# A change to a kernel

A Trainium2 kernel in raw Bass. Each change is traced through the code before it is run; then its result is given, and at the end why.

## The inputs

The reference program's inputs, by name, type and shape:

~~~text
L0_attn_x: float32 [4, 512, 256]
L0_attn_wq_codes: float32 [256, 2048]
L0_attn_wq_scales: float32 [8, 2048]
L0_attn_bq: float32 [2048]
L0_attn_wk_codes: float32 [256, 2048]
L0_attn_wk_scales: float32 [8, 2048]
L0_attn_bk: float32 [2048]
L0_attn_wv_codes: float32 [256, 2048]
L0_attn_wv_scales: float32 [8, 2048]
L0_attn_bv: float32 [2048]
L0_attn_wo_codes: float32 [2048, 256]
L0_attn_wo_scales: float32 [64, 256]
L0_attn_bo: float32 [256]
L0_ffn_W: float32 [256, 256]
L0_ffn_gate_w: float32 [8, 256]
L0_ffn_A: float32 [8, 16, 256]
L0_ffn_B: float32 [8, 256, 16]
L0_c: float32 [4, 256]
L0_wmod: float32 [256, 1536]
~~~

## The kernel

This version passes the check below. Parts that the changes do not touch are left out, as marked.

~~~python
import concourse.bass as bass
from concourse import mybir
from contextlib import ExitStack
def kernel_body(
    nc: bass.Bass,
    x: bass.AP,
    wq_codes: bass.AP,
    wq_scales: bass.AP,
    bq: bass.AP,
    wk_codes: bass.AP,
    wk_scales: bass.AP,
    bk: bass.AP,
    wv_codes: bass.AP,
    wv_scales: bass.AP,
    bv: bass.AP,
    wo_codes: bass.AP,
    wo_scales: bass.AP,
    bo: bass.AP,
    ffn_w: bass.AP,
    gate_w: bass.AP,
    lora_a: bass.AP,
    lora_b: bass.AP,
# ... lines 23 to 25 left out
):
    f32 = mybir.dt.float32
    f32r = mybir.dt.float32r
    ALU = mybir.AluOpType
    ACT = mybir.ActivationFunctionType
    AX = mybir.AxisListType
    B, S, D = x.shape
    FEAT = wq_codes.shape[1]
    HD = 128
    P = 128
    PAIRS = FEAT // (2 * HD)
    PW = 2 * HD
    DC = D // P
    QT = S // P
    BLK = D // wq_scales.shape[0]
    NB = P // BLK
    SPB = 2
    SPP = SPB * B
    EXP, RANK = lora_a.shape[0], lora_a.shape[1]
    ER = EXP * RANK
    O = ffn_w.shape[0]
    LORA_ALPHA = 16.0
    EPS = 1e-5
    MODS = wmod.shape[1] // P
    SA, CA, GA, SB, CB, GB = (DC * i for i in range(6))
    NT = B * QT
    SCORE_SCALE = float(HD) ** -0.5
    assert D == 256 and S == 512 and ER == P and B == 4
    with ExitStack() as ctx:
        def sb(name, shape, dt=f32):
            return ctx.enter_context(nc.sbuf_tensor(name, shape, dt))
        def sem(name):
            return ctx.enter_context(nc.semaphore(name))
        ident = sb("ident", [P, P])
        x_nat = sb("x_nat", [P, NT, D])
        hT_hi = sb("hT_hi", [P, DC, B * S], f32r)
        hT_lo = sb("hT_lo", [P, DC, B * S], f32r)
        hT32 = sb("hT32", [P, 2, S])
# ... lines 64 to 66 left out
        w_hi = {m: sb(f"w{m}_hi", [P, 2, PW], f32r) for m in "qkvo"}
        w_lo = {m: sb(f"w{m}_lo", [P, 2, PW], f32r) for m in "qkvo"}
        stage = sb("stage", [P, 8, 2 * PW])
        def staged(i):
            return {m: stage[:, i + 2 * "qkvo".index(m)].rearrange("p (c n) -> p c n", c=2) for m in "qkvo"}
        codes, scales = staged(0), staged(1)
        w32 = scales
# ... lines 74 to 79 left out
        G = P // 32
# ... lines 81 to 94 left out
        NH = FEAT // P
        VECS = 3 * NH
        c_raw = sb("c_raw", [B * DC, P])
        vec_raw = sb("vec_raw", [VECS, P])
        vecT = sb("vecT", [P, VECS])
        bias = vecT[:, 0:3 * NH].rearrange("p (n h) -> p n h", n=3)
        bias_now = sb("bias_now", [P, 2, 2])
# ... lines 102 to 133 left out
        GROUPS = ((0, 1, 2), (3,))
        GT = 3 * QT
# ... lines 136 to 142 left out
        def bank(name):
            return ctx.enter_context(nc.psum_tensor(name, [P, S], f32))
        score_ps = [bank(f"score{i}") for i in range(QT)]
        qv_ps, ky_ps = bank("qv"), bank("ky")
        o_ps = [bank("o"), bank("y")]
# ... lines 148 to 151 left out
        ident_0, ident_ok, iota_ok, half_ok = (sem(n) for n in ("ident_0", "ident_ok", "iota_ok", "half_ok"))
        ld_c, c_tr, ld_vec, vec_tr, vec_ok, ld_wmod, ld_wmod2, ld_ffn = (
            sem(n) for n in ("ld_c", "c_tr", "ld_vec", "vec_tr", "vec_ok", "ld_wmod", "ld_wmod2", "ld_ffn"))
        ld_x_first, ld_b = sem("ld_x_first"), sem("ld_b")
        ld_x = [sem(f"ld_x{b}") for b in range(B)]
        ld_w = {m: sem(f"ld_w{m}") for m in "qkvo"}
        ld_w_first = {m: sem(f"ld_w{m}_first") for m in "qkvo"}
        c_exped, silu_step, mod_mm, mod_ok = (sem(n) for n in ("c_exped", "silu_step", "mod_mm", "mod_ok"))
        mod2_mm, guard_step, guard_ok, gate_tr, gate_ev, gate_kept, ld_ga, ld_gb = (
            sem(n) for n in ("mod2_mm", "guard_step", "guard_ok", "gate_tr", "gate_ev", "gate_kept", "ld_ga", "ld_gb"))
        bo_mm, bo_ok, bv_zero, ld_bo, bv_ok, ga_bo_ok = (sem(n) for n in ("bo_mm", "bo_ok", "bv_zero", "ld_bo", "bv_ok", "ga_bo_ok"))
        zb_ok, shift_ok, zin_ok, hb_hi = sem("zb_ok"), sem("shift_ok"), sem("zin_ok"), sem("hb_hi")
        end_tr, end_hi_ok, p_lo_dve = sem("end_tr"), sem("end_hi_ok"), sem("p_lo_dve")
# ... lines 165 to 167 left out
        bias_ok = sem("bias_ok")
        ffn_tr, ffn_ev = sem("ffn_tr"), sem("ffn_ev")
        ln_step, ln_var, ln_rstd, z_ok = (sem(n) for n in ("ln_step", "ln_var", "ln_rstd", "z_ok"))
        h_tr, h_ev, h_hi, h_lo = (sem(n) for n in ("h_tr", "h_ev", "h_hi", "h_lo"))
        w_prod = {m: sem(f"w{m}_prod") for m in "qkvo"}
        wq_scaled = sem("wq_scaled")
        w_hi_ok = {m: sem(f"w{m}_hi_ok") for m in "qkvo"}
        w_ok = {m: sem(f"w{m}_ok") for m in "qkvo"}
# ... lines 176 to 188 left out
        gate_dram = nc.dram_tensor("gate_rows", (B, 2, D), f32, kind="Internal").ap()
        mod_cols = wmod.rearrange("(c p) n -> p c n", p=P)
        CODES = dict(q=wq_codes, k=wk_codes, v=wv_codes, o=wo_codes)
        SCALES = dict(q=wq_scales, k=wk_scales, v=wv_scales, o=wo_scales)
        LDW = 16 * 3
        LDW_FIRST = 16 * 5
        INPUT_AT = {1: 2, 3: 3}
        INPUT_BANKS = {0: score_ps[2:4], 1: o_ps, 2: o_ps, 3: (o_ps[0], ky_ps)}
        def batch_of(s):
            return (s % SPP) // SPB
        def tokens(b):
            return slice(b * S, (b + 1) * S)
        def ag_view(u):
            return (qv_ps, ky_ps)[u][:, 0:2 * (ER + EXP)].rearrange("p (t n) -> p t n", t=2)
        def hwT_bank(b):
            return qv_ps
        MOVED = 16 * G * G
        def landed(p, s):
            return MOVED * (SPP // 2) * p + MOVED * (s // 2 + 1)
        def flat(v):
            return v.rearrange("p i k q -> p (i k q)")
        def turned(par, kt):
            return pT32[:, par, :, :, kt, :].rearrange("p a i q -> p i a q")
        def load_weights(queue, m, p):
            if m == "o":
                rows = CODES[m].rearrange("(h p) d -> p h d", p=P)
                queue.dma_start(codes[m][:, :, :], rows[:, bass.ds(2 * p, 2), :]).then_inc(ld_w[m], 16)
                for j in range(2):
                    start = 2 * NB * D * p + j * NB * D
                    src = bass.AP(SCALES[m].tensor, start, [[D, NB], [0, BLK], [1, D]])
                    queue.dma_start(scales[m][:, j], src).then_inc(ld_w[m], 16)
                return
            cols = CODES[m].rearrange("(c p) f -> p c f", p=P)
            queue.dma_start(codes[m][:, :, :], cols[:, :, bass.ds(PW * p, PW)]).then_inc(ld_w[m], 16)
            for c in range(DC):
                start = PW * p + c * NB * FEAT
                src = bass.AP(SCALES[m].tensor, start, [[FEAT, NB], [0, BLK], [1, PW]])
                queue.dma_start(scales[m][:, c], src).then_inc(ld_w[m], 16)
        def load_first(queue, m):
            if m == "o":
                rows = CODES[m].rearrange("(h p) d -> p h d", p=P)[:, 0:2]
                at, row, half = [BLK * a for a in range(NB)], D, NB * D
            else:
                rows = CODES[m].rearrange("(c p) f -> p c f", p=P)[:, :, 0:PW]
                at, row, half = [BLK * a for a in range(NB)], FEAT, NB * FEAT
            queue.dma_start(codes[m][:, :, :], rows).then_inc(ld_w_first[m], 16)
            for a in range(NB):
                src = bass.AP(SCALES[m].tensor, a * row, [[0, BLK], [half, 2], [1, PW]])
                queue.dma_start(scales[m][at[a]:at[a] + BLK], src).then_inc(ld_w_first[m], 16)
        def split(t, kt):
            return t[:, kt].rearrange("p (i a q) -> p i a q", i=QT, a=G)
        block = ctx.enter_context(nc.Block())
        @block.sync
        def _(sp):
            sp.dma_start(c_raw[:, :], cond.rearrange("b (c p) -> (b c) p", p=P)).then_inc(ld_c, 16)
            first = x[0].rearrange("(p t) d -> p t d", p=P)
            sp.dma_start(x_nat[:, 0:2], first[:, 0:2]).then_inc(ld_x_first, 16)
            sp.dma_start(x_nat[:, 2:QT], first[:, 2:QT]).then_inc(ld_x[0], 16)
            sp.dma_start(wmod_1, mod_cols[:, :, 0:GA * P]).then_inc(ld_wmod, 16)
            def load_x(b):
                sp.dma_start(x_nat[:, b * QT:(b + 1) * QT], x[b].rearrange("(p t) d -> p t d", p=P)).then_inc(ld_x[b], 16)
            load_first(sp, "q")
            load_first(sp, "k")
            load_x(1)
            load_first(sp, "v")
            load_x(2)
            load_first(sp, "o")
            load_x(3)
            sp.dma_start(wmod_2, mod_cols[:, :, GA * P:MODS * P]).then_inc(ld_wmod2, 16)
            def pair(p, first=False, last=False):
                for s in range(SPP - 1 if last else SPP):
                    n = SPP * p + s
                    par = s % 2
                    sp.wait_ge(pB_ok, QT * (n + 1))
                    for a in range(G):
                        for g in range(G):
                            sp.dma_start(flat(pT32[32 * g:32 * (g + 1), par, a]),
                                         flat(pB[32 * a:32 * (a + 1), par, g])).then_inc(p_land[par], 16)
# ... lines 267 to 270 left out
            for i in range(2 * B):
                sp.wait_ge(res_ok, i + 1)
                rows = out[i // 2].rearrange("(p t) d -> p t d", p=P)
                sp.dma_start(rows[:, 2 * (i % 2):2 * (i % 2) + 2], x_nat[:, 2 * i:2 * i + 2]).then_inc(stored, 16)
            sp.wait_ge(stored, 16 * 2 * B)
        @block.gpsimd
        def _(pool):
# ... lines 278 to 288 left out
            def inverse_std(i):
                pool.wait_ge(ln_var, i + 1)
                if 0 < i < 2 * B - 1:
                    pool.tensor_tensor(mv[:, i % B, :, 0], mv[:, i % B, :, 0], minus_one[:, :].to_broadcast([P, QT]),
                                       ALU.mult).then_inc(neg_ok, 1)
                pool.tensor_tensor(rstd[:, i % B], var_eps[:, i % B], minus_half[:, :].to_broadcast([P, QT]),
                                   ALU.pow).then_inc(ln_rstd, 1)
                if 0 < i < 2 * B - 1:
                    pool.wait_ge(ln_rstd, i + 1)
                    pool.wait_ge(neg_ok, i)
                    pool.tensor_tensor(shift[:, i % B], rstd[:, i % B], mv[:, i % B, :, 0], ALU.mult).then_inc(shift_ok, 1)
            def product(m, p):
                if isinstance(p, int) and p == 0:
                    pool.wait_ge(ld_w_first[m], LDW_FIRST)
                else:
                    pool.wait_ge(ld_w[m], LDW * p)
                if m == "q":
                    pool.wait_ge(wq_scaled, p)
                pool.tensor_tensor(w32[m][:, :, :], codes[m][:, :, :], scales[m][:, :, :], ALU.mult).then_inc(w_prod[m], 1)
            def parts(m, p, j):
                if m == "v":
                    cut, done = (slice(None), slice(None), slice(None)), p
                elif m == "o":
                    cut, done = (slice(None), j, slice(None)), 2 * p + j
                else:
                    cut, done = (slice(None), slice(None), slice(j * HD, (j + 1) * HD)), 2 * p + j
                pool.wait_ge(w_prod[m], p + 1)
                pool.tensor_tensor(w_hi[m][cut], w32[m][cut], one[:, 0:1].to_broadcast([P, PW]) if m == "o" else ones[:, 0:1].to_broadcast([P, 2, HD if m in "qk" else PW]), ALU.mult).then_inc(w_hi_ok[m], 1)
                pool.wait_ge(w_hi_ok[m], done + 1)
                pool.tensor_tensor(w_lo[m][cut], w32[m][cut], w_hi[m][cut].bitcast(f32), ALU.subtract).then_inc(w_ok[m], 1)
            def input_lo(b):
                for c in range(DC):
                    if b < 2:
                        pool.wait_ge(h_hi, DC * b + c + 1)
                    else:
                        pool.wait_ge(hb_hi, DC * (b - 2) + c + 1)
                    pool.tensor_tensor(hT_lo[:, c, tokens(b)], hT32[:, c], hT_hi[:, c, tokens(b)].bitcast(f32),
                                       ALU.subtract).then_inc(h_lo, 1)
            def v_low(count, par, half):
                pool.wait_ge(v_hi_ok, count)
                pool.wait_ge(v_ok, count)
                pool.tensor_tensor(v_lo[:, par, 2 * half:2 * half + 2], v32[:, half],
                                   v_hi[:, par, 2 * half:2 * half + 2].bitcast(f32), ALU.subtract).then_inc(v_lo_ok, 1)
            def prob_low(n, par, kts=range(QT)):
                for kt in kts:
                    pool.wait_ge(p_hi_ok, QT * n + kt + 1)
                    pool.tensor_tensor(split(pT_lo, kt), turned(par, kt), split(pT_hi, kt).bitcast(f32),
                                       ALU.subtract).then_inc(p_lo_ok, 1)
            inverse_std(0)
            parts("q", 0, 0)
            product("k", 0)
            parts("k", 0, 0)
            parts("q", 0, 1)
            inverse_std(1)
            product("v", 0)
            parts("v", 0, 0)
            parts("k", 0, 1)
            v_low(1, 0, 0)
            def gate(b):
                pool.wait_ge(y_ok, QT * (SPP * (PAIRS - 1) + SPB * (b + 1)))
                pool.wait_ge(ld_ga, 16)
                pool.tensor_tensor(y_acc[:, b * QT:(b + 1) * QT], y_acc[:, b * QT:(b + 1) * QT],
                                   ga_row[:, b:b + 1].to_broadcast([P, QT, D]), ALU.mult).then_inc(yg_ok[b], 1)
            def add_gated_bo(b):
                pool.wait_ge(ld_ga, 16)
                pool.wait_ge(bo_ok, 1)
                if b >= 2:
                    pool.wait_ge(xb_ok[b - 2], 1)
                pool.tensor_tensor(ga_bo[:, b % 2], ga_row[:, b], bo_row[:, :], ALU.mult).then_inc(ga_bo_ok, 1)
                pool.wait_ge(ga_bo_ok, b + 1)
                pool.tensor_tensor(x_nat[:, b * QT:(b + 1) * QT], x_nat[:, b * QT:(b + 1) * QT],
                                   ga_bo[:, b % 2:b % 2 + 1].to_broadcast([P, QT, D]), ALU.add).then_inc(xb_ok[b], 1)
            def times_gb(b):
                pool.wait_ge(ffn_ev, 2)
                pool.wait_ge(ld_gb, 16)
                pool.tensor_tensor(w_gb[b], wT[:, :, :], gb_row[:, b:b + 1].to_broadcast([P, DC, O]), ALU.mult).then_inc(wg_ok[b], 1)
                pool.tensor_tensor(b_gb[b], bT[:, :], gb_row[:, b], ALU.mult).then_inc(wg_ok[b], 1)
            def pair(p, first=False, last=False):
                for s in range(SPP):
# ... lines 368 to 427 left out
            N = SPP * PAIRS
            def weighted_rows(b):
                g = (0, 0, 0, 1)[b]
                pool.wait_ge(wmat_ok, g + 1)
                rows = lora[b].rearrange("p t (e r) -> p (t e) r", e=EXP)
                weights = wmat[:, b * QT:(b + 1) * QT].rearrange("p t e -> p (t e)")
                pool.tensor_tensor(rows, rows, weights.unsqueeze(2).to_broadcast([P, QT * EXP, RANK]), ALU.mult).then_inc(hw_ok, 1)
# ... lines 435 to 438 left out
            rows = slice(2 * QT, 3 * QT)
            pool.tensor_tensor(x_nat[:, rows], y_acc[:, rows], x_nat[:, rows], ALU.add).then_inc(x1_ok, 1)
            inverse_std(B + 2)
            inverse_std(B + 3)
# ... lines 443 to 445 left out
        def _(act):
            for i, vec in enumerate((bq, bk, bv)):
                act.dma_start(vec_raw[i * NH:(i + 1) * NH, :], vec.rearrange("(h p) -> h p", p=P)).then_inc(ld_vec, 16)
            act.wait_ge(bv_zero, 1)
            act.dma_start(bv_wo[0:1], bo.rearrange("(o d) -> o d", o=1)).then_inc(ld_bo, 16)
            act.wait_ge(c_tr, 1)
            act.activation(c_exp[:, :], o_ps[0][:, 0:B * DC], ACT.Exp, scale=-1.0).then_inc(c_exped, 1)
            def scale_codes(p):
                act.wait_ge(ld_w["q"], LDW * p)
                act.wait_ge(w_prod["q"], p)
                act.activation(codes["q"][:, :, :], codes["q"][:, :, :], ACT.Copy, scale=SCORE_SCALE).then_inc(wq_scaled, 1)
            act.wait_ge(mod_mm, 1)
            act.activation(modT[:, SA:SA + DC], ky_ps[:, 0:DC * B].rearrange("p (j b) -> p j b", b=B), ACT.Copy).then_inc(mod_ok, 1)
            act.activation(modT[:, CA:CA + DC], ky_ps[:, DC * B:2 * DC * B].rearrange("p (j b) -> p j b", b=B), ACT.Copy,
                           bias=1.0).then_inc(mod_ok, 1)
            act.wait_ge(mod_ok, 2)
            def input_high(b, c, bank):
                act.wait_ge(h_tr, DC * b + c + 1)
                if b:
                    act.wait_ge(h_lo, DC * (b - 1) + c + 1)
                act.activation(hT32[:, c], bank[:, :], ACT.Identity, bias=modT[:, SA + c, b:b + 1],
                               scale=modT[:, CA + c, b:b + 1]).then_inc(h_ev, 1)
            for c in range(DC):
                input_high(0, c, score_ps[2 + c])
            act.wait_ge(vec_ok, 2)
            act.activation(bias_now[:, 0:2], bias[:, 0:2, 0:2], ACT.Copy).then_inc(bias_ok, 1)
            act.wait_ge(bias_ok, 1)
            def q_high(count, j):
                act.wait_ge(q_mm, count)
                act.activation(q_hi[:, :], qv_ps[:, :], ACT.Identity, bias=bias_now[:, 0, j:j + 1]).then_inc(q_hi_ok, 1)
            def k_high(count, j):
                act.wait_ge(k_mm, count)
                act.activation(k_hi[:, :], ky_ps[:, :], ACT.Identity, bias=bias_now[:, 1, j:j + 1]).then_inc(k_hi_ok, 1)
            def v_out(count, par, half, bank=qv_ps):
                act.wait_ge(v_mm, count)
                ps = bank[:, :].rearrange("p (t f) -> p t f", t=2)
                act.activation(v_hi[:, par, 2 * half:2 * half + 2, :], ps, ACT.Copy).then_inc(v_hi_ok, 1)
                if not (isinstance(count, int) and count <= 2):
                    act.wait_ge(v_lo_ok, count - 2)
                act.activation(v32[:, half], ps, ACT.Copy).then_inc(v_ok, 1)
            def o_high(count, bank=o_ps[0]):
                act.wait_ge(o_mm, count)
                act.activation(o_hi[:, :], bank[:, :], ACT.Copy).then_inc(o_hi_ok, 1)
            def prob_high(par, have, to=pT_hi):
                act.wait_ge(p_land[par], have)
                for kt in range(QT):
                    act.activation(split(to, kt), turned(par, kt), ACT.Copy).then_inc(p_hi_ok, 1)
            def mod_columns(first, count):
                return o_ps[1][:, first * B:(first + count) * B].rearrange("p (j b) -> p j b", b=B)
            def normalise(b, tiles):
                act.wait_ge(shift_ok, b)
                if b >= 2:
                    act.wait_ge(h_tr, DC * (b - 1))
                for t in tiles:
                    act.activation(z[:, b % 2, t], x_nat[:, b * QT + t], ACT.Identity, bias=shift[:, b, t:t + 1],
                                   scale=rstd[:, b, t:t + 1]).then_inc(zin_ok, 1)
            def input_cast(b, c):
                act.wait_ge(h_ev, DC * b + c + 1)
                act.activation(hT_hi[:, c, tokens(b)], hT32[:, c], ACT.Copy).then_inc(hb_hi, 1)
            def ffn_normalise(b):
                act.wait_ge(shift_ok, B + b)
                for t in range(QT):
                    act.activation(z_2[:, t] if b == 2 else z[:, b % 2, t], x_nat[:, b * QT + t], ACT.Identity, bias=shift[:, b, t:t + 1],
                                   scale=rstd[:, b, t:t + 1]).then_inc(zb_ok, 1)
            def ffn_input_out(b, c, bank):
                act.wait_ge(z2_tr, DC * b + (c + 1 if b else DC))
                act.activation(h2T[b][:, c], bank[:, :], ACT.Identity, bias=modT[:, SB + c, b:b + 1],
                               scale=modT[:, CB + c, b:b + 1]).then_inc(z2_ev, 1)
            def lora_out(b):
                if b == 0:
                    act.wait_ge(v_lo_ok, SPP * PAIRS)
                for u in range(2):
                    act.wait_ge(ag_mm, 2 * b + u + 1)
                    t = b * QT + 2 * u
                    act.activation(lora[b][:, 2 * u:2 * u + 2], ag_view(u)[:, :, 0:ER], ACT.Copy).then_inc(ag_ev, 1)
                    act.activation(logit[:, t:t + 2], ag_view(u)[:, :, ER:ER + EXP], ACT.Copy).then_inc(ag_ev, 1)
# ... lines 522 to 633 left out
            N = SPP * PAIRS
            def odds(g):
                act.wait_ge(margin_ok, g + 1)
                gt = QT * len(GROUPS[g])
                act.activation(top[:, 4, 0:gt], top[:, 3, 0:gt], ACT.Exp).then_inc(e2_ok, 1)
            def weighted_lora_out(b):
                act.wait_ge(hw_tr, b + 1)
                act.activation(hwT[b], hwT_bank(b)[:, :], ACT.Copy).then_inc(hwT_ok, 1)
            def ffn_input_high(b):
                for c in range(DC):
                    ffn_input_out(b, c, (qv_ps, ky_ps)[c])
# ... lines 645 to 664 left out
        def _(dve):
# ... lines 666 to 672 left out
            def link(ins):
                steps[0] += 1
                ins.then_inc(ln_step, 1)
                dve.wait_ge(ln_step, steps[0])
            def row_statistics(b, t):
                dve.bn_stats(stats[:, b, t], x_nat[:, b * QT + t]).then_inc(ln_step, 1)
                steps[0] += 1
            def variances(b):
                dve.wait_ge(ln_step, steps[0])
                for t in range(QT):
                    dve.bn_aggr(mv[:, b, t], stats[:, b, t]).then_inc(ln_step, 1)
                steps[0] += QT
                dve.wait_ge(ln_step, steps[0])
                dve.tensor_scalar(var_eps[:, b], mv[:, b, :, 1], EPS, None, ALU.add).then_inc(ln_var, 1)
            def statistics(b):
                for t in range(QT):
                    row_statistics(b, t)
                variances(b)
            def normalise(i):
                b = i % B
                dve.wait_ge(ln_rstd, i + 1)
                for t in range(QT):
                    dve.scalar_tensor_tensor(out=z[:, b % 2, t], in0=x_nat[:, b * QT + t], scalar=mv[:, b, t, 0:1],
                                             in1=rstd[:, b, t:t + 1].to_broadcast([P, D]), op0=ALU.subtract,
                                             op1=ALU.mult).then_inc(z_ok, 1)
            def input_hi(b, c):
                dve.wait_ge(h_ev, DC * b + c + 1)
                dve.tensor_copy(hT_hi[:, c, tokens(b)], hT32[:, c]).then_inc(h_hi, 1)
            def input_lo(b, c):
                dve.wait_ge(h_hi, DC * b + c + 1)
                dve.tensor_tensor(hT_lo[:, c, tokens(b)], hT32[:, c], hT_hi[:, c, tokens(b)].bitcast(f32),
                                  ALU.subtract).then_inc(h_lo, 1)
            def magnitude_guard(part):
                v = modT[:, :, :].rearrange("p (t k) b -> p t k b", t=2)[:, :, GA:GA + DC]
                tmp = [guard[:, i] for i in range(2)]
                if part == 0:
                    dve.wait_ge(mod_ok, 5)
                    dve.tensor_scalar(tmp[0], v, -1.0, None, ALU.mult).then_inc(guard_step, 1)
                elif part == 1:
                    dve.wait_ge(guard_step, 1)
                    dve.scalar_tensor_tensor(out=tmp[0], in0=tmp[0], scalar=0.25, in1=v, op0=ALU.max, op1=ALU.max).then_inc(guard_step, 1)
                elif part == 2:
                    dve.tensor_scalar(tmp[1], v, 0.0, 2.0, ALU.is_ge, ALU.mult).then_inc(guard_step, 1)
                else:
                    dve.wait_ge(guard_step, 3)
                    dve.scalar_tensor_tensor(out=v, in0=tmp[1], scalar=-1.0, in1=tmp[0], op0=ALU.add,
                                             op1=ALU.mult).then_inc(guard_ok, 1)
            for t in range(QT):
                if t % 2 == 0:
                    dve.wait_ge((ld_x_first, ld_x[0])[t // 2], 16)
                row_statistics(0, t)
            variances(0)
            normalise(0)
            dve.wait_ge(ld_w_first["q"], LDW_FIRST)
            dve.scalar_tensor_tensor(out=w32["q"][:, :, :], in0=codes["q"][:, :, :], scalar=SCORE_SCALE, in1=scales["q"][:, :, :],
                                     op0=ALU.mult, op1=ALU.mult).then_inc(w_prod["q"], 1)
            for c in range(DC):
                input_hi(0, c)
                input_lo(0, c)
            dve.wait_ge(vec_tr, 1)
            dve.tensor_copy(vecT[:, NH:VECS], o_ps[1][:, NH:VECS]).then_inc(vec_ok, 1)
            dve.tensor_scalar(vecT[:, 0:NH], o_ps[1][:, 0:NH], SCORE_SCALE, None, ALU.mult).then_inc(vec_ok, 1)
            dve.wait_ge(vec_ok, 2)
            dve.wait_ge(ld_x[1], 16)
            statistics(1)
            def q_low(count, head):
                dve.wait_ge(q_hi_ok, count)
                dve.scalar_tensor_tensor(out=q_lo[:, :], in0=qv_ps[:, :], scalar=bias[:, 0, head], in1=q_hi[:, :].bitcast(f32),
                                         op0=ALU.add, op1=ALU.subtract).then_inc(q_ok, 1)
            def k_low(count, head):
                dve.wait_ge(k_hi_ok, count)
                dve.scalar_tensor_tensor(out=k_lo[:, :], in0=ky_ps[:, :], scalar=bias[:, 1, head], in1=k_hi[:, :].bitcast(f32),
                                         op0=ALU.add, op1=ALU.subtract).then_inc(k_ok, 1)
            def o_low(count, bank=o_ps[0]):
                dve.wait_ge(o_hi_ok, count)
                dve.tensor_tensor(o_lo[:, :], bank[:, :], o_hi[:, :].bitcast(f32), ALU.subtract).then_inc(o_ok, 1)
            def bv_through_wo(p, heads=range(2)):
                dve.wait_ge(w_prod["o"], p + 1)
                for j in heads:
                    bv_j = bias[:, 2, bass.ds(2 * p + j, 1)]
                    if isinstance(p, int) and p == 0 and j == 0:
                        dve.wait_ge(ld_bo, 16)
                    else:
                        dve.wait_ge(bv_ok, 2 * p + j)
                    dve.scalar_tensor_tensor(out=bv_wo, in0=w32["o"][:, j], scalar=bv_j, in1=bv_wo,
                                             op0=ALU.mult, op1=ALU.add).then_inc(bv_ok, 1)
            def y_view(t, banks):
                return banks[t // 2][:, (t % 2) * D:(t % 2 + 1) * D]
            def y_add(n, b, ring, fresh, banks=y_ps):
                dve.wait_ge(inv_ok, n + 1)
                for t in range(QT):
                    if t % 2 == 0:
                        dve.wait_ge(y_mm, DC * n + t // 2 + 1)
                    rows = y_acc[:, b * QT + t]
                    if fresh:
                        dve.tensor_scalar(rows, y_view(t, banks), inv_sum[:, ring, t:t + 1], None, ALU.mult).then_inc(y_ok, 1)
                    else:
                        dve.scalar_tensor_tensor(out=rows, in0=y_view(t, banks), scalar=inv_sum[:, ring, t:t + 1], in1=rows,
                                                 op0=ALU.mult, op1=ALU.add).then_inc(y_ok, 1)
            q_low(1, slice(0, 1))
            k_low(1, slice(0, 1))
            def head_slice(p, s):
                if s < 0:
                    h = 2 * p + s
                elif s >= SPP:
                    h = 2 * p + 2
                else:
                    h = 2 * p + s % 2
                return bass.ds(h, 1)
            def gate(b):
                dve.wait_ge(ld_ga, 16)
                dve.wait_ge(y_ok, QT * (SPP * (PAIRS - 1) + SPB * (b + 1)))
                dve.tensor_tensor(y_acc[:, b * QT:(b + 1) * QT], y_acc[:, b * QT:(b + 1) * QT],
                                  ga_row[:, b:b + 1].to_broadcast([P, QT, D]), ALU.mult).then_inc(yg_ok[b], 1)
            def attended(b):
                dve.wait_ge(yg_ok[b], 1)
                dve.wait_ge(xb_ok[b], 1)
                rows = slice(b * QT, (b + 1) * QT)
                dve.tensor_tensor(x_nat[:, rows], y_acc[:, rows], x_nat[:, rows], ALU.add).then_inc(x1_ok, 1)
                dve.wait_ge(x1_ok, b + 1)
            def prob_low(n, par, kts):
                for kt in kts:
                    dve.wait_ge(p_hi_ok, QT * n + kt + 1)
                    dve.tensor_tensor(split(end_lo[:, 0], kt), turned(par, kt), split(end_hi[:, 0], kt).bitcast(f32),
                                      ALU.subtract).then_inc(p_lo_dve, 1)
# ... lines 798 to 802 left out
                    def maximum(i):
                        dve.wait_ge(s_mm, QT * n + i + 1)
                        dve.tensor_reduce(neg_max[:, i:i + 1], score_ps[i][:, :], AX.X, ALU.max,
                                          negate=True).then_inc(max_ok, 1)
                    def inverse():
                        dve.wait_ge(exp_ok, QT * (n + 1))
                        dve.reciprocal(inv_sum[:, s % 4], row_sum[:, s % 2]).then_inc(inv_ok, 1)
                    def turn(i):
                        dve.wait_ge(exp_ok, QT * n + i + 1)
                        if i == 0 and not early:
                            dve.wait_ge(p_land[s % 2], landed(p, s - 2))
                        if i == QT - 1 and not early:
                            dve.wait_ge(p_lo_ok, QT * (n - 1))
                        dve.transpose(pB[:, s % 2, :, i].rearrange("p g k q -> p k g q"),
                                      prob[:, i].rearrange("p (k g q) -> p k g q", k=QT, g=G)).then_inc(pB_ok, 1)
# ... lines 818 to 871 left out
            N = SPP * PAIRS
            chained = [0]
            def chain(ins):
                chained[0] += 1
                ins.then_inc(router_step, 1)
                dve.wait_ge(router_step, chained[0])
            def wide(v):
                return v.unsqueeze(2).to_broadcast([P, v.shape[1], EXP])
# ... lines 880 to 884 left out
                def row(i):
                    return top[:, i, 0:gt]
                def first_greatest(src, most, hot):
                    chain(dve.tensor_reduce(most, src, AX.X, ALU.max))
                    chain(dve.tensor_tensor(cand_, src, wide(most), ALU.is_equal))
                    chain(dve.scalar_tensor_tensor(out=cand_, in0=cand_, scalar=-float(EXP), in1=iota_,
                                                   op0=ALU.mult, op1=ALU.add))
                    chain(dve.tensor_reduce(row(7), cand_, AX.X, ALU.min))
                    chain(dve.tensor_tensor(hot, cand_, wide(row(7)), ALU.is_equal))
# ... lines 894 to 908 left out
            def residual(b):
                for i in range(2 * b, 2 * b + 2):
                    dve.wait_ge(f_mm, i + 1)
                    dve.tensor_tensor(x_nat[:, 2 * i:2 * i + 2], f_banks[i][:, :].rearrange("p (t d) -> p t d", t=2),
                                      x_nat[:, 2 * i:2 * i + 2], ALU.add).then_inc(res_ok, 1)
            dve.wait_ge(iota_ok, EXP)
            dve.wait_ge(v_lo_ok, N)
            def end_low(kt):
                dve.wait_ge(end_hi_ok, kt + 1)
                dve.tensor_tensor(end_lo[:, 1, kt], end_ps[kt][:, :], end_hi[:, 1, kt].bitcast(f32), ALU.subtract).then_inc(p_lo_dve, 1)
# ... lines 919 to 937 left out
        def _(pe):
            def three(dst, a, b_, first, last):
                (a_hi, a_lo), (b_hi, b_lo) = a, b_
                pe.matmul(dst, a_hi, b_hi, start=first, stop=False)
                pe.matmul(dst, a_hi, b_lo, start=False, stop=False)
                return pe.matmul(dst, a_lo, b_hi, start=False, stop=last)
            pe.wait_ge(ident_ok, 1)
            pe.wait_ge(ld_c, 16)
            pe.transpose(o_ps[0][:, 0:B * DC], c_raw[:, :], ident[0:B * DC, 0:B * DC]).then_inc(c_tr, 1)
            for i in range(20):
                pe.transpose(score_ps[0][:, (i % QT) * P:(i % QT + 1) * P], ident[:, :], ident[:, :])
            pe.wait_ge(ld_wmod, 16)
            pe.wait_ge(silu_ok, 1)
            silu = c_silu[:, :].rearrange("p (b c) -> p c b", c=DC)
            for j in range(SA, GA):
                for c in range(DC):
                    ins = pe.matmul(ky_ps[:, j * B:(j + 1) * B], wmod_1[:, c, j * P:(j + 1) * P], silu[:, c],
                                    start=(c == 0), stop=(c == DC - 1))
            ins.then_inc(mod_mm, 1)
            def transpose_input(b):
                if b == 0:
                    pe.wait_ge(z_ok, QT)
                else:
                    pe.wait_ge(zin_ok, QT * b)
                banks = INPUT_BANKS[b]
                for c in range(DC):
                    for t in range(QT):
                        ins = pe.transpose(banks[c][:, t * P:(t + 1) * P], z[:, b % 2, t, c * P:(c + 1) * P], ident[:, :])
                    ins.then_inc(h_tr, 1)
            transpose_input(0)
            pe.wait_ge(ld_vec, 16 * 3)
            pe.transpose(o_ps[1][:, 0:VECS], vec_raw[:, :], ident[0:VECS, 0:VECS]).then_inc(vec_tr, 1)
            for i in range(14):
                pe.transpose(score_ps[0][:, (i % QT) * P:(i % QT + 1) * P], ident[:, :], ident[:, :])
            def project(dst, m, j, b, by_half=False):
                for c in range(DC):
                    if by_half:
                        pe.wait_ge(h_lo, c + 1)
                    cut = (slice(None), c, slice(j * HD, (j + 1) * HD))
                    ins = three(dst[:, :], (w_hi[m][cut], w_lo[m][cut]),
                                (hT_hi[:, c, tokens(b)], hT_lo[:, c, tokens(b)]), c == 0, c == DC - 1)
                return ins
            def project_v(b, half, bank=qv_ps, tiles=range(2)):
                for t in tiles:
                    first = b * S + (2 * half + t) * P
                    for c in range(DC):
                        cut = (slice(None), c, slice(first, first + P))
                        ins = three(bank[:, t * PW:(t + 1) * PW], (hT_hi[cut], hT_lo[cut]),
                                    (w_hi["v"][:, c], w_lo["v"][:, c]), c == 0, c == DC - 1)
                return ins
            pe.wait_ge(w_ok["q"], 1)
            project(qv_ps, "q", 0, 0, True).then_inc(q_mm, 1)
            pe.wait_ge(w_ok["k"], 1)
            pe.wait_ge(mod_ok, 2)
            project(ky_ps, "k", 0, 0).then_inc(k_mm, 1)
            for i in range(10):
                pe.transpose(score_ps[0][:, (i % QT) * P:(i % QT + 1) * P], ident[:, :], ident[:, :])
            def weighted(n, vpar, j):
                for kt in range(QT):
                    pe.wait_ge(p_lo_ok, QT * n + kt + 1)
                    cut = (slice(None), vpar, kt, slice(j * HD, (j + 1) * HD))
                    ins = three(o_ps[0][:, :], (v_hi[cut], v_lo[cut]), (pT_hi[:, kt], pT_lo[:, kt]), kt == 0, kt == QT - 1)
                ins.then_inc(o_mm, 1)
            def weighted_end(j, bank):
                for kt in range(QT):
                    pe.wait_ge(p_lo_dve, QT * j + kt + 1)
                    cut = (slice(None), (B - 1) % 2, kt, slice(j * HD, (j + 1) * HD))
                    ins = three(bank[:, :], (v_hi[cut], v_lo[cut]), (end_hi[:, j, kt], end_lo[:, j, kt]), kt == 0, kt == QT - 1)
                ins.then_inc(o_mm, 1)
            def end_transposes():
                pe.wait_ge(exp_ok, QT * SPP * PAIRS)
                pe.wait_ge(ag_ev, QT)
                for kt in range(QT):
                    for i in range(QT):
                        ins = pe.transpose(end_ps[kt][:, i * P:(i + 1) * P], prob[:, i, kt * P:(kt + 1) * P], ident[:, :])
                    ins.then_inc(end_tr, 1)
            def out_project(t, j, banks=y_ps):
                cut = (slice(None), slice(t * P, (t + 1) * P))
                ins = three(banks[t // 2][:, (t % 2) * D:(t % 2 + 1) * D], (o_hi[cut], o_lo[cut]),
                            (w_hi["o"][:, j], w_lo["o"][:, j]), True, True)
                if t % 2:
                    ins.then_inc(y_mm, 1)
            def modulation_columns(part):
                for j in range(2 * part, 2 * part + 2):
                    for c in range(DC):
                        ins = pe.matmul(o_ps[1][:, j * B:(j + 1) * B], wmod_2[:, c, j * P:(j + 1) * P], silu[:, c],
                                        start=(c == 0), stop=(c == DC - 1))
                return ins
            def gate_rows(bank):
                for i, m in enumerate((GA, GA + 1, GB, GB + 1)):
                    ins = pe.transpose(bank[0:B, i * P:(i + 1) * P], modT[:, m, :], ident[:, :])
                return ins
            def bo_everywhere():
                pe.wait_ge(bv_ok, 2 * PAIRS)
                pe.matmul(ky_ps[:, 0:D], one[:, 0:1].to_broadcast([P, P]), bv_wo, start=True, stop=True).then_inc(bo_mm, 1)
            def ffn_dense_weights():
                pe.wait_ge(ld_ffn, 16 * 3)
                for c in range(DC):
                    for r in range(O // P):
                        ins = pe.transpose(ky_ps[:, c * O + r * P:c * O + (r + 1) * P], w_raw[:, r, c * P:(c + 1) * P], ident[:, :])
                ins.then_inc(ffn_tr, 1)
            def ffn_router_weights():
                for c in range(DC):
                    at = c * (ER + EXP)
                    pe.transpose(ky_ps[:, at:at + ER], a_raw[:, c * P:(c + 1) * P], ident[:, :])
                    ins = pe.transpose(ky_ps[:, at + ER:at + ER + EXP], g_raw[:, c * P:(c + 1) * P], ident[0:EXP, 0:EXP])
                ins.then_inc(ffn_tr, 1)
            def ffn_lora_weights():
                pe.wait_ge(ld_b, 16 * (O // P))
                for r in range(O // P):
                    ins = pe.transpose(o_ps[0][:, r * P:(r + 1) * P], b_raw[:, r].rearrange("p e r -> p (e r)"), ident[:, :])
                ins.then_inc(ffn_tr, 1)
# ... lines 1050 to 1062 left out
            def lora_rows(b):
                pe.wait_ge(z2_ev, DC * (b + 1))
                for t in range(QT):
                    for c in range(DC):
                        ins = pe.matmul(ag_view(t // 2)[:, t % 2], h2T[b][:, c, t * P:(t + 1) * P], agT[:, c],
                                        start=(c == 0), stop=(c == DC - 1))
                    if t % 2:
                        ins.then_inc(ag_mm, 1)
            def f_tile(b, k):
                return f_banks[2 * b + k // 2][:, (k % 2) * D:(k % 2 + 1) * D]
            def dense(b, half):
                pe.wait_ge(wg_ok[b], 2)
                for k in range(2 * half, 2 * half + 2):
                    for c in range(DC):
                        ins = pe.matmul(f_tile(b, k), h2T[b][:, c, k * P:(k + 1) * P], w_gb[b][:, c],
                                        start=(c == 0 and k % 2 == 0), stop=False)
                ins.then_inc(dense_mm, 1)
            def lora_transpose(b):
                pe.wait_ge(hw_ok, b + 1)
                if b:
                    pe.wait_ge(hwT_ok, b)
                for t in range(QT):
                    ins = pe.transpose(hwT_bank(b)[:, t * P:(t + 1) * P], lora[b][:, t], ident[:, :])
                ins.then_inc(hw_tr, 1)
            def lora_add(b):
                pe.wait_ge(hwT_ok, b + 1)
                for k in range(QT):
                    ins = pe.matmul(f_tile(b, k), hwT[b][:, k * P:(k + 1) * P], b_gb[b], start=False, stop=(k % 2 == 1))
                    if k % 2:
                        ins.then_inc(f_mm, 1)
# ... lines 1093 to 1205 left out
            N = SPP * PAIRS
# ... lines 1207 to 1242 left out
_INS = ["L0_attn_x", "L0_attn_wq_codes", "L0_attn_wq_scales", "L0_attn_bq", "L0_attn_wk_codes", "L0_attn_wk_scales",
        "L0_attn_bk", "L0_attn_wv_codes", "L0_attn_wv_scales", "L0_attn_bv", "L0_attn_wo_codes", "L0_attn_wo_scales",
        "L0_attn_bo", "L0_ffn_W", "L0_ffn_gate_w", "L0_ffn_A", "L0_ffn_B", "L0_c", "L0_wmod"]
_OUTS = [((4, 512, 256), "float32")]
def kernel(**inputs):
# ... lines 1248 to 1253 left out
    for name in _INS:
        a = _np.ascontiguousarray(inputs[name])
        arrays[f"in_{name}_dram"] = a
        args.append(nc.dram_tensor(f"in_{name}_dram", a.shape, _mybir.dt.from_np(a.dtype), kind="ExternalInput").ap())
    for i, (shape, dtype) in enumerate(_OUTS):
        dt = _mybir.dt.from_np(_np.dtype(dtype))
        args.append(nc.dram_tensor(f"out_{i}_dram", shape, dt, kind="ExternalOutput").ap())
# ... lines 1261 to 1265 left out
~~~

## The check

Each version is built for the chip and then run in the instruction-level simulator with its race detector on. The run must end, and the outputs must be finite and agree with the reference within bounds. A version can fail by a data race, a semaphore race, a deadlock, NaN or inf, wrong values, a read of memory that it has not written, or a refusal by the build. The simulator fills memory that was never written with NaN and refuses most reads of bytes that still belong to an earlier tile.

## Change 1, to the kernel above

~~~diff
--- before.py
+++ after.py
@@ -155,7 +155,9 @@
         ld_x_first, ld_b = sem("ld_x_first"), sem("ld_b")
         ld_x = [sem(f"ld_x{b}") for b in range(B)]
         ld_w = {m: sem(f"ld_w{m}") for m in "qkvo"}
-        ld_w_first = {m: sem(f"ld_w{m}_first") for m in "qkvo"}
+        ld_w_first = {m: sem(f"ld_w{m}_first") for m in "vo"}
+        ld_head = {m: [sem(f"ld_head_{m}{j}") for j in range(2)] for m in "qk"}
+        w_half, h0_hi = {m: sem(f"w{m}_half") for m in "qk"}, sem("h0_hi")
         c_exped, silu_step, mod_mm, mod_ok = (sem(n) for n in ("c_exped", "silu_step", "mod_mm", "mod_ok"))
         mod2_mm, guard_step, guard_ok, gate_tr, gate_ev, gate_kept, ld_ga, ld_gb = (
             sem(n) for n in ("mod2_mm", "guard_step", "guard_ok", "gate_tr", "gate_ev", "gate_kept", "ld_ga", "ld_gb"))
@@ -226,15 +228,21 @@
                 queue.dma_start(scales[m][:, c], src).then_inc(ld_w[m], 16)
         def load_first(queue, m):
             if m == "o":
-                rows = CODES[m].rearrange("(h p) d -> p h d", p=P)[:, 0:2]
-                at, row, half = [BLK * a for a in range(NB)], D, NB * D
+                rows, row, half = CODES[m].rearrange("(h p) d -> p h d", p=P)[:, 0:2], D, NB * D
             else:
-                rows = CODES[m].rearrange("(c p) f -> p c f", p=P)[:, :, 0:PW]
-                at, row, half = [BLK * a for a in range(NB)], FEAT, NB * FEAT
+                rows, row, half = CODES[m].rearrange("(c p) f -> p c f", p=P)[:, :, 0:PW], FEAT, NB * FEAT
             queue.dma_start(codes[m][:, :, :], rows).then_inc(ld_w_first[m], 16)
             for a in range(NB):
                 src = bass.AP(SCALES[m].tensor, a * row, [[0, BLK], [half, 2], [1, PW]])
-                queue.dma_start(scales[m][at[a]:at[a] + BLK], src).then_inc(ld_w_first[m], 16)
+                queue.dma_start(scales[m][BLK * a:BLK * (a + 1)], src).then_inc(ld_w_first[m], 16)
+        def load_head(queue, m, j):
+            cols = slice(j * HD, (j + 1) * HD)
+            queue.dma_start(codes[m][:, :, cols], CODES[m].rearrange("(c p) f -> p c f", p=P)[:, :, cols]).then_inc(ld_head[m][j], 16)
+            for a in range(NB):
+                src = bass.AP(SCALES[m].tensor, a * FEAT + j * HD, [[0, BLK], [NB * FEAT, 2], [1, HD]])
+                queue.dma_start(scales[m][BLK * a:BLK * (a + 1), :, cols], src).then_inc(ld_head[m][j], 16)
+        def head_cut(j):
+            return slice(None), slice(None), slice(j * HD, (j + 1) * HD)
         def split(t, kt):
             return t[:, kt].rearrange("p (i a q) -> p i a q", i=QT, a=G)
         block = ctx.enter_context(nc.Block())
@@ -247,10 +255,12 @@
             sp.dma_start(wmod_1, mod_cols[:, :, 0:GA * P]).then_inc(ld_wmod, 16)
             def load_x(b):
                 sp.dma_start(x_nat[:, b * QT:(b + 1) * QT], x[b].rearrange("(p t) d -> p t d", p=P)).then_inc(ld_x[b], 16)
-            load_first(sp, "q")
-            load_first(sp, "k")
+            load_head(sp, "q", 0)
+            load_head(sp, "k", 0)
             load_x(1)
             load_first(sp, "v")
+            load_head(sp, "q", 1)
+            load_head(sp, "k", 1)
             load_x(2)
             load_first(sp, "o")
             load_x(3)
@@ -312,14 +322,17 @@
                     cut, done = (slice(None), j, slice(None)), 2 * p + j
                 else:
                     cut, done = (slice(None), slice(None), slice(j * HD, (j + 1) * HD)), 2 * p + j
-                pool.wait_ge(w_prod[m], p + 1)
+                if isinstance(p, int) and p == 0 and m in "qk" and j == 0:
+                    pool.wait_ge(w_half[m], 1)
+                else:
+                    pool.wait_ge(w_prod[m], p + 1)
                 pool.tensor_tensor(w_hi[m][cut], w32[m][cut], one[:, 0:1].to_broadcast([P, PW]) if m == "o" else ones[:, 0:1].to_broadcast([P, 2, HD if m in "qk" else PW]), ALU.mult).then_inc(w_hi_ok[m], 1)
                 pool.wait_ge(w_hi_ok[m], done + 1)
                 pool.tensor_tensor(w_lo[m][cut], w32[m][cut], w_hi[m][cut].bitcast(f32), ALU.subtract).then_inc(w_ok[m], 1)
             def input_lo(b):
                 for c in range(DC):
-                    if b < 2:
-                        pool.wait_ge(h_hi, DC * b + c + 1)
+                    if b == 1:
+                        pool.wait_ge(h_hi, c + 2)
                     else:
                         pool.wait_ge(hb_hi, DC * (b - 2) + c + 1)
                     pool.tensor_tensor(hT_lo[:, c, tokens(b)], hT32[:, c], hT_hi[:, c, tokens(b)].bitcast(f32),
@@ -336,12 +349,10 @@
                                        ALU.subtract).then_inc(p_lo_ok, 1)
             inverse_std(0)
             parts("q", 0, 0)
-            product("k", 0)
-            parts("k", 0, 0)
+            product("v", 0)
+            inverse_std(1)
+            parts("v", 0, 0)
             parts("q", 0, 1)
-            inverse_std(1)
-            product("v", 0)
-            parts("v", 0, 0)
             parts("k", 0, 1)
             v_low(1, 0, 0)
             def gate(b):
@@ -454,6 +465,8 @@
                 act.wait_ge(ld_w["q"], LDW * p)
                 act.wait_ge(w_prod["q"], p)
                 act.activation(codes["q"][:, :, :], codes["q"][:, :, :], ACT.Copy, scale=SCORE_SCALE).then_inc(wq_scaled, 1)
+            act.wait_ge(vec_ok, 2)
+            act.activation(bias_now[:, 0:2], bias[:, 0:2, 0:2], ACT.Copy).then_inc(bias_ok, 1)
             act.wait_ge(mod_mm, 1)
             act.activation(modT[:, SA:SA + DC], ky_ps[:, 0:DC * B].rearrange("p (j b) -> p j b", b=B), ACT.Copy).then_inc(mod_ok, 1)
             act.activation(modT[:, CA:CA + DC], ky_ps[:, DC * B:2 * DC * B].rearrange("p (j b) -> p j b", b=B), ACT.Copy,
@@ -467,8 +480,10 @@
                                scale=modT[:, CA + c, b:b + 1]).then_inc(h_ev, 1)
             for c in range(DC):
                 input_high(0, c, score_ps[2 + c])
-            act.wait_ge(vec_ok, 2)
-            act.activation(bias_now[:, 0:2], bias[:, 0:2, 0:2], ACT.Copy).then_inc(bias_ok, 1)
+            act.wait_ge(h_ev, 2)
+            act.activation(hT_hi[:, 1, tokens(0)], hT32[:, 1], ACT.Copy).then_inc(h0_hi, 1)
+            act.wait_ge(w_half["k"], 1)
+            act.activation(w_hi["k"][head_cut(0)], w32["k"][head_cut(0)], ACT.Copy).then_inc(w_hi_ok["k"], 1)
             act.wait_ge(bias_ok, 1)
             def q_high(count, j):
                 act.wait_ge(q_mm, count)
@@ -699,7 +714,10 @@
                 dve.wait_ge(h_ev, DC * b + c + 1)
                 dve.tensor_copy(hT_hi[:, c, tokens(b)], hT32[:, c]).then_inc(h_hi, 1)
             def input_lo(b, c):
-                dve.wait_ge(h_hi, DC * b + c + 1)
+                if c:
+                    dve.wait_ge(h0_hi, 1)
+                else:
+                    dve.wait_ge(h_hi, 1)
                 dve.tensor_tensor(hT_lo[:, c, tokens(b)], hT32[:, c], hT_hi[:, c, tokens(b)].bitcast(f32),
                                   ALU.subtract).then_inc(h_lo, 1)
             def magnitude_guard(part):
@@ -722,16 +740,24 @@
                     dve.wait_ge((ld_x_first, ld_x[0])[t // 2], 16)
                 row_statistics(0, t)
             variances(0)
-            normalise(0)
-            dve.wait_ge(ld_w_first["q"], LDW_FIRST)
-            dve.scalar_tensor_tensor(out=w32["q"][:, :, :], in0=codes["q"][:, :, :], scalar=SCORE_SCALE, in1=scales["q"][:, :, :],
-                                     op0=ALU.mult, op1=ALU.mult).then_inc(w_prod["q"], 1)
-            for c in range(DC):
-                input_hi(0, c)
-                input_lo(0, c)
             dve.wait_ge(vec_tr, 1)
             dve.tensor_copy(vecT[:, NH:VECS], o_ps[1][:, NH:VECS]).then_inc(vec_ok, 1)
             dve.tensor_scalar(vecT[:, 0:NH], o_ps[1][:, 0:NH], SCORE_SCALE, None, ALU.mult).then_inc(vec_ok, 1)
+            normalise(0)
+            def head_product(m, j):
+                dve.wait_ge(ld_head[m][j], LDW_FIRST)
+                cut = head_cut(j)
+                dve.scalar_tensor_tensor(out=w32[m][cut], in0=codes[m][cut], scalar=SCORE_SCALE if m == "q" else 1.0,
+                                         in1=scales[m][cut], op0=ALU.mult,
+                                         op1=ALU.mult).then_inc(w_prod[m] if j else w_half[m], 1)
+            head_product("q", 0)
+            head_product("k", 0)
+            input_hi(0, 0)
+            input_lo(0, 0)
+            input_lo(0, 1)
+            dve.wait_ge(w_hi_ok["k"], 1)
+            dve.tensor_tensor(w_lo["k"][head_cut(0)], w32["k"][head_cut(0)], w_hi["k"][head_cut(0)].bitcast(f32),
+                              ALU.subtract).then_inc(w_ok["k"], 1)
             dve.wait_ge(vec_ok, 2)
             dve.wait_ge(ld_x[1], 16)
             statistics(1)
@@ -771,6 +797,8 @@
                                                  op0=ALU.mult, op1=ALU.add).then_inc(y_ok, 1)
             q_low(1, slice(0, 1))
             k_low(1, slice(0, 1))
+            head_product("q", 1)
+            head_product("k", 1)
             def head_slice(p, s):
                 if s < 0:
                     h = 2 * p + s
@@ -946,6 +974,8 @@
             pe.transpose(o_ps[0][:, 0:B * DC], c_raw[:, :], ident[0:B * DC, 0:B * DC]).then_inc(c_tr, 1)
             for i in range(20):
                 pe.transpose(score_ps[0][:, (i % QT) * P:(i % QT + 1) * P], ident[:, :], ident[:, :])
+            pe.wait_ge(ld_vec, 16 * 3)
+            pe.transpose(o_ps[1][:, 0:VECS], vec_raw[:, :], ident[0:VECS, 0:VECS]).then_inc(vec_tr, 1)
             pe.wait_ge(ld_wmod, 16)
             pe.wait_ge(silu_ok, 1)
             silu = c_silu[:, :].rearrange("p (b c) -> p c b", c=DC)
@@ -965,9 +995,7 @@
                         ins = pe.transpose(banks[c][:, t * P:(t + 1) * P], z[:, b % 2, t, c * P:(c + 1) * P], ident[:, :])
                     ins.then_inc(h_tr, 1)
             transpose_input(0)
-            pe.wait_ge(ld_vec, 16 * 3)
-            pe.transpose(o_ps[1][:, 0:VECS], vec_raw[:, :], ident[0:VECS, 0:VECS]).then_inc(vec_tr, 1)
-            for i in range(14):
+            for i in range(5):
                 pe.transpose(score_ps[0][:, (i % QT) * P:(i % QT + 1) * P], ident[:, :], ident[:, :])
             def project(dst, m, j, b, by_half=False):
                 for c in range(DC):
@@ -990,7 +1018,7 @@
             pe.wait_ge(w_ok["k"], 1)
             pe.wait_ge(mod_ok, 2)
             project(ky_ps, "k", 0, 0).then_inc(k_mm, 1)
-            for i in range(10):
+            for i in range(8):
                 pe.transpose(score_ps[0][:, (i % QT) * P:(i % QT + 1) * P], ident[:, :], ident[:, :])
             def weighted(n, vpar, j):
                 for kt in range(QT):
~~~

### Trace

1. Hunks in order.
- Semaphores: `ld_w_first` kept for "vo"; new `ld_head[m][j]`, `w_half`, `h0_hi`.
- `load_first`: `at` inlined. New `load_head`, `head_cut`.
- sync: q and k loaded per head; head 1 after v.
- gpsimd `parts`: head 0 of q/k at p=0 waits `w_half`. `input_lo` waits `h_hi` at c+2 for b==1. Opening order changed; `product("k",0)` and `parts("k",0,0)` gone.
- scalar: `bias_now` moved up; new copies to `hT_hi[:,1]` and `w_hi["k"]` head 0.
- vector: `input_lo` waits `h0_hi` for c=1; vecT copies earlier; `head_product`; `w_lo["k"]` head 0; head 1 products after `k_low`.
- tensor: vec transpose (o_ps[1]) before modulation; fewer warm-up transposes into score_ps[0].

2. Load counts. `LDW_FIRST = 16 * 5`, so the passing `load_first` issues 1+NB = 5 DMAs and NB=4, BLK=32. `load_head` issues one codes DMA and four scales DMAs on `ld_head[m][j]`: 80. The wait `dve.wait_ge(ld_head[m][j], LDW_FIRST)` demands all five in full. Each (m, j) has its own semaphore, so no other DMA's partial increments can fill the count.

3. Load addresses. For head 1, a=2: start is 2*FEAT+128, pattern [[0,32],[4*FEAT,2],[1,128]] into partitions 64:96, both chunks, columns 128:256. Chunk c needs scale row c*4+2, which matches. The largest start plus span stays in row 7, column 255. Shapes agree: [32,2,128] on both sides. Partitions are stepped only by dim 0.

4. Is the in-place product safe against the later DMA? `w32 = scales`, so `head_product("q",0)` writes scales q columns 0:128 while `load_head("q",1)` may be writing columns 128:256. The byte sets are disjoint, and each run is 512 B, which the Trainium skill's DMA page gives as the size at which read-modify-write stops. `head_product("q",1)` touches only columns 128:256, after its own 80.

5. q path. The vector engine increments `w_half["q"]` after head 0, and gpsimd `parts("q",0,0)` waits for it and cuts columns 0:128. `w_hi_ok["q"]` becomes 1, the wait is done+1=1, and `w_ok["q"]` becomes 1. `parts("q",0,1)` waits `w_prod["q"]`≥1, which only `head_product("q",1)` raises, then `w_hi_ok["q"]`≥2. Totals after p=0 are w_prod 1, w_hi_ok 2, w_ok 2, as before. `scale_codes(1)` still waits `w_prod["q"]`≥1, after both vector reads of codes.

6. k path. Who writes each piece of head 0 before its reader? Vector writes w32 k and increments `w_half["k"]`. Scalar waits it, writes `w_hi["k"]` and makes `w_hi_ok["k"]` 1. Vector waits that, writes `w_lo["k"]` and makes `w_ok["k"]` 1. Tensor waits 1. The vector reread of its own w32 is covered through `w_half` and `w_hi_ok`. The scalar copy writes the f32r tile, the rounding role `v_hi` and `q_hi` already have on that engine. All operands are SBUF at partition 0 with equal shape [128,2,128].

7. Can gpsimd's increments meet those k waits? `parts("k",0,1)` starts with `w_prod["k"]`≥1, raised by `head_product("k",1)`, which the vector queue holds behind its wait on `w_hi_ok["k"]`≥1 and behind the w_lo instruction. ScalarE/VectorE queues are strict FIFO by the PSUM page of the Trainium skill. So gpsimd's second `w_hi_ok` and second `w_ok` come after the first ones. A later reload waiting for two `w_ok["k"]` covers the new scalar and vector reads of w32 as well. That kills the suspicion of a mixed increment.

8. `hT_hi` for batch 0. Scalar `input_high(0,0)` and `(0,1)` give h_ev 1 and 2. Then `act.wait_ge(h_ev, 2)` orders its own read of hT32[:,1], and the copy raises `h0_hi`. Vector `input_hi(0,0)` waits h_ev 1 and raises h_hi to 1. `input_lo(0,0)` waits h_hi 1, `input_lo(0,1)` waits h0_hi 1. h_lo reaches 1, then 2. Tensor `project(..., True)` waits h_lo 1 before c=0 and 2 before c=1, so both scalar and vector writes of hT_hi are visible through the chain. `project(ky_ps,"k",...)` follows on the same queue.

9. Batch 1 counts. h_hi now ends batch 0 at 1 instead of 2. Batch 1's `input_hi` raises it to 2 and 3; gpsimd waits c+2 = 2 and 3. That fits. For b≥2 the waits on hb_hi are unchanged; h0_hi is separate, so hb_hi is not shifted. The calls in `pair` are left out; an unseen direct wait on h_hi cannot be judged. Reuse of hT32: scalar `input_high(1,c)` waits h_lo c+1, after the vector reads; its own copy read was earlier in its FIFO and fed h_lo 2.

10. vec path. Tensor waits ld_vec 48, transposes to o_ps[1] and raises vec_tr. Its producers, the three scalar DMAs, are issued before any scalar wait. Vector waits vec_tr and copies, vec_ok 2. Scalar waits vec_ok 2 and writes bias_now, then `bias_ok` 1 is awaited before q_high. Bank o_ps[1] has no scalar reader then; scalar reads o_ps[0] for c_exp, another bank. The next printed tensor writer of o_ps[1] is `transpose_input(1)`, which waits zin_ok 4; scalar issues those normalises after vec_ok 2. The later vector read of vecT in q_low stands behind the retained `dve.wait_ge(vec_ok, 2)`.

11. Deadlock run. Vector: statistics, vec_tr (independent of silu on tensor), normalise(0) on ln_rstd 1 from gpsimd's first call, products, then h_ev from scalar. Scalar needs mod_mm (tensor, silu, producer in left-out lines) and h_tr, which needs z_ok 4, already raised. Scalar then needs w_half k, issued by vector before its h_ev wait. Vector needs h0_hi, then w_hi_ok k: both scalar, neither waiting on vector beyond that. No cycle.

12. gpsimd order: parts q0, product v (DMA only), inverse_std(1) on ln_var 2 (vector statistics(1)), parts v, parts q1. The last waits `head_product("q",1)`, behind k_low(1). k_low needs k_mm, which needs w_ok q 1, w_ok k 1, h_lo 2 and mod_ok 2, none from gpsimd after parts q0. Even if scalar's left-out order puts normalise(1) or v_out(1) before k_high, shift_ok 1 and w_ok v are produced earlier in gpsimd's list. v_low stays last, as before.

13. Removed waits. `ld_w_first["q"]` and `["k"]` were read by the vector product and `product("k",0)`, both gone; `product("o",0)`, wherever called, finds its key. `input_lo` on gpsimd is not printed for b=0. Semaphores grow by five; the total cannot be formed. No SBUF tile is added.

14. PSUM and warm-up. Warm-up transposes target score_ps[0]; batch 0 uses score_ps[2:4]. Fewer of them changes no data. ky_ps: scalar's mod reads end before `mod_ok` 2, which tensor awaits before projecting k.

15. Values. k is codes*1.0*scales, exact in the extra multiply; q uses the same constant and order as before. w_hi and w_lo split identically in form.

16. Weighing: no fault found in the printed lines. The riskiest new access is the scalar write of `w_hi["k"]` head 0, read by tensor; it is closed by `dve.wait_ge(w_hi_ok["k"], 1)` ahead of the `w_ok["k"]` increment. The residue is unseen waits on h_hi or on the renamed semaphores. The forecast is a pass.

Verdict before the run: it passes the check (chance of passing: 88 in 100).

### Result

The version passed the check.

## Why change 1 passed

A near version failed with a semaphore race:

~~~text
SemaphoreRace: SP (I-72) increments semaphore 124:ld_head_q from 80 to 96 and is not ordered after DVE (I-2221)'s wait for it >= 80, which can be met by SP (I-56) (incremented it to 16), SP (I-57) (incremented it to 32), SP (I-58) (incremented it to 48), SP (I-59) (incremented it to 64), SP (I-60) (incremented it to 80) and also by SP (I-57) (incremented it to 32), SP (I-58) (incremented it to 48), SP (I-59) (incremented it to 64), SP (I-60) (incremented it to 80) and this update: on hardware the wait may pass after either.
~~~

From that version to this one:

~~~diff
--- before.py
+++ after.py
@@ -157,5 +157,5 @@
         ld_w = {m: sem(f"ld_w{m}") for m in "qkvo"}
         ld_w_first = {m: sem(f"ld_w{m}_first") for m in "vo"}
-        ld_head = {m: sem(f"ld_head_{m}") for m in "qk"}
+        ld_head = {m: [sem(f"ld_head_{m}{j}") for j in range(2)] for m in "qk"}
         w_half, h0_hi = {m: sem(f"w{m}_half") for m in "qk"}, sem("h0_hi")
         c_exped, silu_step, mod_mm, mod_ok = (sem(n) for n in ("c_exped", "silu_step", "mod_mm", "mod_ok"))
@@ -238,8 +238,8 @@
         def load_head(queue, m, j):
             cols = slice(j * HD, (j + 1) * HD)
-            queue.dma_start(codes[m][:, :, cols], CODES[m].rearrange("(c p) f -> p c f", p=P)[:, :, cols]).then_inc(ld_head[m], 16)
+            queue.dma_start(codes[m][:, :, cols], CODES[m].rearrange("(c p) f -> p c f", p=P)[:, :, cols]).then_inc(ld_head[m][j], 16)
             for a in range(NB):
                 src = bass.AP(SCALES[m].tensor, a * FEAT + j * HD, [[0, BLK], [NB * FEAT, 2], [1, HD]])
-                queue.dma_start(scales[m][BLK * a:BLK * (a + 1), :, cols], src).then_inc(ld_head[m], 16)
+                queue.dma_start(scales[m][BLK * a:BLK * (a + 1), :, cols], src).then_inc(ld_head[m][j], 16)
         def head_cut(j):
             return slice(None), slice(None), slice(j * HD, (j + 1) * HD)
@@ -746,5 +746,5 @@
             normalise(0)
             def head_product(m, j):
-                dve.wait_ge(ld_head[m], LDW_FIRST * (j + 1))
+                dve.wait_ge(ld_head[m][j], LDW_FIRST)
                 cut = head_cut(j)
                 dve.scalar_tensor_tensor(out=w32[m][cut], in0=codes[m][cut], scalar=SCORE_SCALE if m == "q" else 1.0,
~~~

The risk is the head 0 wait while head 1's loads to the same tiles are already issued. `load_head` issues five DMAs per head, and the sync queue holds no wait between `load_head(sp, "q", 0)` and `load_head(sp, "q", 1)`. Head 0's wait must therefore be met by its own five completions alone. `.then_inc(ld_head[m][j], 16)` with `dve.wait_ge(ld_head[m][j], LDW_FIRST)` does that: 5 × 16 = 80, with nothing else on that semaphore.

The near version had one `ld_head[m]` and waited `LDW_FIRST * (j + 1)`. Its message shows I-56 to I-60 raising it to 80 and I-72 raising it to 96. Counting the sync DMAs in code order makes I-72 the codes load of q head 1. I-57 to I-60 plus I-72 also sum to 80, so the wait could pass with I-56, the head 0 codes, not landed.

The deciding rule comes from the message and from the Trainium skill's DMA page. DMAs finish independently, and two in flight on one semaphore can fill each other's count. The page reports stale data from this on trn2. For this kernel it is not run on a chip.

The trace in hindsight. The forecast was right. Step 2 decided it: "Each (m, j) has its own semaphore, so no other DMA's partial increments can fill the count", which is exactly what the near version lacked. Recounted: 1 + 4 DMAs give 80; semaphores net 7 − 2 = 5; `h_hi` is 1 after batch 0, then 2 and 3. Steps 9, 11 and 12 rested partly on left-out lines (calls in `pair`, the silu producer, scalar's order). The pass settles those doubts for the simulator: no stale wait on `h_hi`, no use of a removed semaphore key and no cycle.

To carry over. When a load is split into parts that are in flight together and an earlier part is waited for alone, check that each part has its own semaphore. A running total on one shared semaphore can be met by the later part's completions.
